# Graph ODE layer and top-two mixture of experts over batch groups

A Trainium2 kernel in raw Bass, and a series of changes to it. Each change is traced through the code, then its result is given.

The kernel propagates node features through eight Euler steps, using precomputed powers of the node and feature matrices, and then applies a router and eight experts to two batch elements per group. PE does the products and transposes, with the float32 operands of its three-matmul products split into a high and a low float32r half. ACT takes most of the high halves, the Gelu and the exponential. DVE and Pool take the low halves, normalisation and routing, and SP moves data. The expert items of group g - 1 run in the same iteration as the propagation of group g, through three scaled buffers, a ring of scs slots and eight PSUM banks that serve many purposes in turn; explicit semaphore counts per group order their reuse across engines.

## The inputs

The reference program's inputs, by name, type and shape:

~~~text
x: float32 [16, 512, 128]
adj: float32 [512, 512]
L0_gnn_alpha_train: float32 [512]
L0_gnn_w: float32 [128, 128]
L0_gnn_d: float32 [128]
L0_gnn_fc_in_w: float32 [128, 128]
L0_gnn_fc_in_b: float32 [128]
L0_ffn_router_w: float32 [8, 128]
L0_ffn_w1: float32 [8, 128, 128]
L0_ffn_b1: float32 [8, 128]
L0_ffn_w2: float32 [8, 128, 128]
L0_ffn_b2: float32 [8, 128]
~~~

## The kernel

This version passes the check below. Parts that the changes do not touch are left out, as marked.

~~~python
import concourse.bass as bass
from concourse import mybir
from contextlib import ExitStack
from math import comb as binomial
FP32 = mybir.dt.float32
F32R = mybir.dt.float32r
I32 = mybir.dt.int32
ALU = mybir.AluOpType
ACT = mybir.ActivationFunctionType
AX = mybir.AxisListType
P = 128
STEPS = 8
DT = 1.0 / STEPS
EPS = 1e-5
BABY = 3
LAG = 5
LOW_DVE = (3, 4, 8, 15)
RING = 6
def build(nc, x, adj, alpha, w, d, fc_w, fc_b, router_w, w1, b1, w2, b2, comb_rows, out):
    B, N, D = x.shape
    E = router_w.shape[0]
    NT = N // P
    GB = 2
    GROUPS = B // GB
    T = NT * GB
    ITEMS = GB * E
    W = GB * D
    C = 2 * E
    V = 5 * E
    K = STEPS + 1
    assert D == P and K == BABY * BABY and N == 512
    ctx = ExitStack()
    with ctx:
        def sb(name, shape, dt=FP32):
            return ctx.enter_context(nc.sbuf_tensor(name, shape, dt))
        def sem(name):
            return ctx.enter_context(nc.semaphore(name))
        ident = sb("ident", [P, P])
        alpha_rows = sb("alpha_rows", [NT, P])
        rows = sb("rows", [E + 2 + E, P])
        cols = sb("cols", [P, NT + E + 2 + E])
        A_COL, B1_COL, D_COL, FB_COL, RT_COL = 0, NT, NT + E, NT + E + 1, NT + E + 2
        node = sb("node", [P, 6, NT])
        ones = sb("ones", [P, P], F32R)
        dclip = sb("dclip", [P, 1])
        LT = sb("LT", [P, BABY, 2, NT, N], F32R)
        M = sb("M", [P, 2, BABY, BABY, D], F32R)
        bias = sb("bias", [P, NT, BABY, D])
        w1s = sb("w1s", [P, 2, E, D], F32R)
        w2s = sb("w2s", [P, 2, E, D], F32R)
        b2s = sb("b2s", [GB * V, GB, D], F32R)
        rts = sb("rts", [P, C], F32R)
# ... lines 53 to 59 left out
        GT = sb("GT", [P, GB, BABY, 2, N], F32R)
        y1s = GT[:, 1].rearrange("p i s n -> p (i s n)")[:, 0:2 * T * D] \
            .rearrange("p (s t b c) -> p s t b c", s=2, t=NT, b=GB)
        Q = sb("Q", [P, BABY, NT, GB, D])
# ... lines 64 to 68 left out
        SK = scr[:, 0]
# ... lines 70 to 81 left out
        combT = sb("combT", [GB * V, N], F32R)
        comb_out = sb("comb_out", [GB * V, N])
        work = sb("work", [P, 5, N])
        hid = work[:, 0:2]
        scaled = work[:, 2:5]
        Lnat = work[:, 0:4]
        w_raw = work[:, 4, 0:2 * P].rearrange("p (k c) -> p k c", c=P)
        wT = work[:, 4, 2 * P:4 * P].rearrange("p (k c) -> p k c", c=P)
        scs = sb("scs", [P, RING, 2, N], F32R)
        Lns = scs[:, 0:NT, :, :].rearrange("p r s n -> p s r n")
        y2s = scs[:, 0:NT].rearrange("p r s n -> p (r s n)")[:, 0:2 * T * D] \
            .rearrange("p (s t b c) -> p s t b c", s=2, t=NT, b=GB)
        yT = sb("yT", [P, N])
        outs = sb("outs", [P, GB, NT, D])
        b2_raw = yT[0:GB * V, :].rearrange("p (s b c) -> p s b c", s=2, c=D)
        b2_high = outs[0:GB * V, 0, 0:GB, :]
        ident_dt = outs[:, 0, GB, :]
        v2_diag = outs[:, 1]
        def rep(i):
            if i % E < 6:
                return GT[:, i // E].rearrange("p i s n -> p (i s) n")[:, i % E, :].bitcast(FP32)
            return Q[:, 1 + i // E].rearrange("p t b c -> p (t b c)").rearrange("p (r n) -> p r n", n=N)[:, i % E - 6, :]
        bank = [ctx.enter_context(nc.psum_tensor(f"bank{i}", [P, 512], FP32)) for i in range(8)]
# ... lines 105 to 149 left out
        LN_OWN = T + 2
        RT_OWN = 23
        GT_BANK = [2, 3, 0, 1]
        Y1_BANK = [2, 3, 0, 1]
        H8_BANK = [4, 5, 6, 7]
        REP_ITEMS = [0, 2, 6, 8, 14]
        Z_ITEM = 11
        UP_BANK, SUM_BANK = [4, 5, 6], [0, 1]
        X0_BANK, X0_SETUP = [0, 5], [6, 7]
        CREP_BANK, FR_BANK, V2_BANK = [1, 2, 3], [2, 0, 7], 2
        ZT_BANK, OT_BANK, LG_BANK, CT_BANK = [7, 3], [2, 6], 7, 7
        x_v = x.rearrange("(g b) (t p) c -> g b p t c", b=GB, p=P)
        out_v = out.rearrange("(g b) (t p) c -> g b p t c", b=GB, p=P)
        def of_group(v, g, b):
            return v[bass.ds(g, 1), b, :, :, :].rearrange("o p t c -> p (o t) c")
        def q_tile(i):
            return (i // 2) % GB, 2 * (i // 4) + i % 2
        def zt_part(s, b):
            return zT_next[:, s, :] if b == GB - 1 else zT[:, s, b, :]
        def wait_low(engine, h, i):
            by_dve = sum(k <= i for k in LOW_DVE)
            if i in LOW_DVE:
                engine.wait_ge(sc_lo_dve, len(LOW_DVE) * h + by_dve)
            else:
                engine.wait_ge(sc_lo_pool, (ITEMS - len(LOW_DVE)) * h + i + 1 - by_dve)
        block = ctx.enter_context(nc.Block())
        @block.sync
        def _(sp):
# ... lines 178 to 187 left out
            def store(h):
                for b in range(GB):
                    sp.wait_ge(out_add, 1 + GB * h + b + 1)
                    sp.dma_start(of_group(out_v, h, b), outs[:, b, :, :]).then_inc(out_stored, 16)
            load_x(0)
            for t in range(NT):
                sp.dma_start(Lnat[:, t, :], adj[t * P:(t + 1) * P, :]).then_inc(adj_in[t], 16)
            sp.dma_start(w_raw[:, 0, :], w).then_inc(w_in, 16)
            for k, src in ((D_COL, d), (FB_COL, fc_b)):
                sp.dma_start(rows[k - NT:k - NT + 1, :], src.rearrange("(o p) -> o p", o=1)).then_inc(rows_in, 16)
            for k, src in ((B1_COL, b1), (RT_COL, router_w)):
                sp.dma_start(rows[k - NT:k - NT + E, :], src).then_inc(rows_in, 16)
            sp.dma_start(w_raw[:, 1, :], fc_w).then_inc(fc_in, 16)
            sp.dma_start(w12_raw[:, 0], w1.rearrange("e c f -> c e f")).then_inc(w12_in, 16)
            sp.dma_start(w12_raw[:, 1], w2.rearrange("e f c -> f e c")).then_inc(w12_in, 16)
# ... lines 203 to 207 left out
            def replicate(h, k, count, b, e):
                first = rep(b * E + e)
                dst = bass.AP(first.tensor, first.offset, [list(first.ap[0]), [N, count], [1, N]])
                src = comb_rows[bass.ds(h, 1), b, e:e + count, :].rearrange("o e n -> (o e) n").partition_broadcast(P)
                sp.dma_start(dst, src).then_inc(rep_in[k], 16)
            def expert_weights(h, g=None):
                sp.wait_ge(ct_copied, h + 1)
                for b in range(GB):
# ... lines 216 to 219 left out
                else:
                    sp.wait_ge(sc_ready, ITEMS * h)
                sp.wait_ge(comb_stored, 32 * h + 32)
                replicate(h, 0, 2, 0, 0)
# ... lines 224 to 244 left out
        def _(pool):
            nc.gpsimd.memset(ident[:, :], 0.0).then_inc(pool_own, 1)
            pool.wait_ge(pool_own, 1)
            nc.gpsimd.affine_select(out=ident[:, :], in_=ident[:, :], compare_op=ALU.not_equal, fill=1.0,
# ... lines 249 to 262 left out
            def item_low(h, i):
                pool.wait_ge(sc_hi, ITEMS * h + i + 1)
                nc.gpsimd.tensor_tensor(scs[:, i % RING, 1, :], scaled[:, i % 3, :],
                                        scs[:, i % RING, 0, :].bitcast(FP32), ALU.subtract).then_inc(sc_lo_pool, 1)
# ... lines 267 to 277 left out
            def iteration(g, first=False, final=False):
                if not first:
                    residual(g - 1)
                if not final:
                    inverse_root(0, g + 1)
                pool.wait_ge(xg_copied, g + 1)
                pool.wait_ge(q_ready, T * g + T)
                nc.gpsimd.tensor_tensor(Q[:, 0], Q[:, 0], xg[:, :, :, :], ALU.add).then_inc(xq_ready, 1)
                if not final:
                    low_x0(g + 1)
                if first:
                    inverse_root(1, g)
                else:
                    for i in range(ITEMS):
                        if i not in LOW_DVE:
                            item_low(g - 1, i)
                        if i == 2:
                            inverse_root(1, g)
# ... lines 296 to 304 left out
        def _(act):
# ... lines 306 to 318 left out
            def high_x0t(g, banks=X0_BANK):
                for b in range(GB):
                    act.wait_ge(x0t_mm, GB * g + b + 1)
                    high(GT[:, b, 0, 0, :], bank[banks[b]][:, :]).then_inc(x0t_hi, 1)
            def high_gt(g, k, turn):
                act.wait_ge(gt_mm, 2 * GB * g + turn + 1)
                high(GT[:, k // 2, 1 + k % 2, 0, :], bank[GT_BANK[k]][:, :]).then_inc(gt_hi, 1)
# ... lines 326 to 330 left out
            for t in range(NT):
                act.wait_ge(adj_in[t], 16)
                nc.scalar.activation(Lnat[:, t, :], Lnat[:, t, :], ACT.Copy,
                                     scale=node[:, 3, t:t + 1]).then_inc(adj_scaled, 1)
            act.wait_ge(lnat_ready, NT)
            high(Lns[:, 0], Lnat).then_inc(lnat_hi, 1)
# ... lines 337 to 348 left out
            high_gt(0, 3, 3)
            act.wait_ge(m_sum, BABY)
            high(M[:, 0], SK.rearrange("p (j i) c -> p j i c", i=BABY)).then_inc(m_hi, 1)
            high_lt(2)
            def copy_sum(h, b):
                act.wait_ge(down_mm, ITEMS * h + E * (b + 1))
                if b:
                    act.wait_ge(ot_mm, GB * h + b)
                high(yT[:, :], bank[SUM_BANK[b]][:, :]).then_inc(yt_copied, 1)
            def high_z(g, b):
                act.wait_ge(zt_mm, GB * g + b + 1)
                high(zt_part(0, b), bank[ZT_BANK[b]][:, :]).then_inc(zt_hi, 1)
            def route_exp(h):
                act.wait_ge(rt_pre, h + 1)
                nc.scalar.activation(rt[:, 1], rt[:, 0], ACT.Exp).then_inc(rt_exp, 1)
# ... lines 364 to 372 left out
            def item_high(h, i):
                act.wait_ge(sc_ready, ITEMS * h + i + 1)
                if i >= RING:
                    act.wait_ge(down_mm, ITEMS * h + i - RING + 1)
                high(scs[:, i % RING, 0, :], scaled[:, i % 3, :]).then_inc(sc_hi, 1)
            def experts(h, g=None, more=False):
                for i in range(ITEMS):
                    act.wait_ge(up_mm, ITEMS * h + i + 1)
                    if i >= 2:
                        act.wait_ge(sc_ready, ITEMS * h + i - 1)
                    e = i % E
                    nc.scalar.activation(hid[:, i % 2, :], bank[UP_BANK[i % 3]][:, :], ACT.Gelu,
                                         bias=cols[:, B1_COL + e:B1_COL + e + 1]).then_inc(gelu_done, 1)
                    if i >= 1:
                        item_high(h, i - 1)
                    if i == Z_ITEM + 1 and g is not None:
                        high_z(g, 0)
                    if i == Z_ITEM + 2:
                        if g is not None:
                            high_z(g, 1)
                        copy_sum(h, 0)
                item_high(h, ITEMS - 1)
                if g is not None:
                    route_exp(g)
                if more:
                    high_x0t(g + 1)
                copy_sum(h, 1)
            def iteration(g, first=False, final=False):
                if not first:
                    move_zt(g - 1)
                    high_gt(g, 3, 3)
                for p in range(2):
                    act.wait_ge(q_ready, T * g + NT * (p + 1))
                    high(y2s[:, 0, 2 * p:2 * p + 2], Q[:, 2, 2 * p:2 * p + 2]).then_inc(y2_hi, 1)
                    if p == 0 and not first:
                        copy_comb(g - 1)
                if not final:
                    high_x0(g + 1)
                for t in range(NT):
                    act.wait_ge(y1_add, NT * g + t + 1)
                    high(y1s[:, 0, t], y1[:, t]).then_inc(y1_hi, 1)
                if not final:
                    copy_x(g + 1)
                if first:
                    high_x0t(g + 1)
                    for k in range(2):
                        high_gt(g + 1, k, k)
                    high_z(g, 0)
                    high_gt(g + 1, 2, 2)
                    high_z(g, 1)
                    route_exp(g)
                else:
                    experts(g - 1, g, not final)
                    if not final:
                        for k in range(3):
                            high_gt(g + 1, k, k)
            iteration(0, first=True)
            with act.Fori(1, GROUPS - 1) as g:
                iteration(g)
            iteration(GROUPS - 1, final=True)
            move_zt(GROUPS - 1)
            copy_comb(GROUPS - 1)
            experts(GROUPS - 1)
        @block.vector
        def _(dve):
            v = nc.vector
            def low(dst, src, hi):
                return v.tensor_tensor(dst, src, hi.bitcast(FP32), ALU.subtract)
            def ln_stats(n, g, src, t):
                v.bn_stats(bn[:, n, t, :], src[:, t // GB, t % GB, :]).then_inc(ln_own[n], 1)
            def ln_var(n, g):
                mean_e, mean_o = bn[:, n, :, 1], bn[:, n, :, 4]
                dve.wait_ge(ln_own[n], LN_OWN * g + T)
                v.tensor_tensor(mv[:, n, 1, :], mean_e, mean_o, ALU.subtract)
                v.tensor_tensor(mv[:, n, 2, :], bn[:, n, :, 2], bn[:, n, :, 5], ALU.add)
                v.tensor_tensor(mv[:, n, 0, :], mean_e, mean_o, ALU.add).then_inc(ln_own[n], 1)
                dve.wait_ge(ln_own[n], LN_OWN * g + T + 1)
                v.tensor_tensor(mv[:, n, 1, :], mv[:, n, 1, :], mv[:, n, 1, :], ALU.mult)
                v.tensor_scalar(mv[:, n, 0, :], mv[:, n, 0, :], 0.5, None, ALU.mult)
                v.tensor_scalar(mv[:, n, 2, :], mv[:, n, 2, :], 1.0 / D, EPS, ALU.mult, ALU.add).then_inc(ln_own[n], 1)
                dve.wait_ge(ln_own[n], LN_OWN * g + T + 2)
                v.scalar_tensor_tensor(out=ve[:, n, :], in0=mv[:, n, 1, :], scalar=0.25, in1=mv[:, n, 2, :],
                                       op0=ALU.mult, op1=ALU.add).then_inc(ln_ve[n], 1)
            def ln_scale(n, dst, src, t):
                return v.tensor_scalar(dst[:, t // GB, t % GB, :], src[:, t // GB, t % GB, :],
                                       mv[:, n, 0, t:t + 1], rstd[:, n, t:t + 1], ALU.subtract, ALU.mult)
            def norm_x_stats(g, b):
                dve.wait_ge(x_in[b], 16 * g + 16)
                for t in range(NT):
                    ln_stats(0, g, xn, t * GB + b)
# ... lines 463 to 469 left out
            own = [0]
            def step(ins):
                own[0] += 1
                ins.then_inc(set_own, 1)
                dve.wait_ge(set_own, own[0])
            def low_lt(k, tiles=range(NT)):
                for a in tiles:
                    dve.wait_ge(lt_hi, NT * k + a + 1)
                    low(LT[:, k, 1, a, :], bank[4 + a][:, :], LT[:, k, 0, a, :]).then_inc(lt_lo, 1)
            def low_x0t(g, b, banks=X0_BANK):
                dve.wait_ge(x0t_hi, GB * g + b + 1)
                low(GT[:, b, 0, 1, :], bank[banks[b]][:, :], GT[:, b, 0, 0, :]).then_inc(x0t_lo, 1)
            def low_gt(g, k, turn):
                dve.wait_ge(gt_hi, 2 * GB * g + turn + 1)
                low(GT[:, k // 2, 1 + k % 2, 1, :], bank[GT_BANK[k]][:, :],
                    GT[:, k // 2, 1 + k % 2, 0, :]).then_inc(gt_lo, 1)
            def power_out(n, first, count, src):
                dve.wait_ge(pow_mm, n)
                v.tensor_copy(Rp[:, first - 1:first - 1 + count, :],
                              src[:, 0:count * P].rearrange("p (k c) -> p k c", c=P)).then_inc(pow_ready, 1)
            dve.wait_ge(rows_t, 1)
            v.tensor_copy(cols[:, 0:NT], bank[0][:, 0:NT]).then_inc(cols_ready, 1)
            dve.wait_ge(sig_exp, 1)
            step(v.tensor_scalar(node[:, 1, :], node[:, 0, :], 1.0, None, ALU.add))
            step(v.reciprocal(node[:, 2, :], node[:, 1, :]))
            v.tensor_scalar(node[:, 3, :], node[:, 2, :], DT * 0.5, None, ALU.mult).then_inc(node_ready, 1)
            step(v.tensor_scalar(node[:, 0, :], node[:, 2, :], -DT * 0.5, 1.0 - DT, ALU.mult, ALU.add))
            for b in range(GB):
                norm_x_stats(0, b)
            ln_var(0, 0)
            dve.wait_ge(pool_const, 1)
            def diagonal(t):
                dve.wait_ge(adj_scaled, t + 1)
                diag = Lnat[:, t, t * P:(t + 1) * P]
                v.scalar_tensor_tensor(out=diag, in0=ident[:, :], scalar=node[:, 0, t:t + 1],
                                       in1=diag, op0=ALU.mult, op1=ALU.add).then_inc(lnat_ready, 1)
            for t in range(NT):
                diagonal(t)
            norm_x_scale(0, 0, 1)
            low_lt(0, [0])
            for b in range(GB):
                dve.wait_ge(x0_hi, b + 1)
                low(x0s[:, 1, :, b], x0[:, :, b], x0s[:, 0, :, b]).then_inc(x0_lo, 1)
                low_lt(0, [b + 1])
            low_lt(0, range(GB + 1, NT))
            dve.wait_ge(rows_t, 2)
            dve.wait_ge(w_t, 1)
            v.tensor_copy(cols[:, NT:], bank[1][:, 2 * P:2 * P + E + 2 + E]).then_inc(cols_ready, 1)
            dve.wait_ge(cols_ready, 2)
            step(v.tensor_scalar(dclip[:, :], cols[:, D_COL:D_COL + 1], 0.0, 1.0, ALU.max, ALU.min))
            v.tensor_copy(wT[:, 0, :], bank[1][:, 0:P])
            v.tensor_scalar(wT[:, 1, :], bank[1][:, 0:P], dclip[:, :], None, ALU.mult).then_inc(wt_ready, 1)
            v.tensor_scalar(ident_dt, ident[:, :], DT, None, ALU.mult)
            v.tensor_scalar(ones[:, :], ident[:, :], 0.0, 1.0, ALU.mult, ALU.add).then_inc(ones_ready, 1)
            dve.wait_ge(weff_mm, 1)
            v.tensor_scalar(Rp[:, 0, :], bank[1][:, P:2 * P], DT, None, ALU.mult).then_inc(pow_ready, 1)
            low_gt(0, 0, 0)
            low_gt(0, 2, 1)
            power_out(1, 2, 1, bank[3])
            for b in range(GB):
                low_x0t(0, b, X0_SETUP)
            step(v.tensor_reduce(node[:, 4, :], Lnat, AX.X, ALU.add))
            power_out(2, 3, 2, bank[3])
            low_lt(1, [0])
            power_out(3, 5, 4, bank[1])
            def sum_powers(i):
                for k in range(STEPS - i):
                    last = v.scalar_tensor_tensor(out=SK[:, k, :], in0=Rp[:, i - 1, :], scalar=DT * binomial(k + i, i),
                                                  in1=ident_dt if i == 1 else SK[:, k, :],
                                                  op0=ALU.mult, op1=ALU.add)
                step(last)
            dve.wait_ge(pow_ready, 4)
            sum_powers(1)
            low_lt(1, [1])
            sum_powers(2)
            low_lt(1, [2])
            for c in range(BABY):
                dve.wait_ge(crep_mm, c + 1)
                for r in range(BABY):
                    k = STEPS - (BABY * c + r)
                    last = v.tensor_scalar(crep[:, k, :], bank[CREP_BANK[c]][:, r * D:(r + 1) * D],
                                           float(binomial(STEPS, k)), None, ALU.mult)
                last.then_inc(crep_ready, 1)
            sum_powers(3)
            low_lt(1, [3])
            for i in range(4, STEPS):
                sum_powers(i)
            step(v.tensor_copy(rts[:, 0:E], cols[:, RT_COL:RT_COL + E]))
            low(rts[:, E:C], cols[:, RT_COL:RT_COL + E], rts[:, 0:E])
            dve.wait_ge(b2_in, 16 * 4 * GB)
            step(v.tensor_copy(b2_high.bitcast(F32R), b2_raw[:, 1]))
            step(v.tensor_tensor(b2_high, b2_raw[:, 1], b2_high, ALU.subtract))
            step(v.tensor_copy(b2s[:, :, :], b2_raw[:, 0]))
            v.tensor_tensor(b2s[:, :, :], b2s[:, :, :].bitcast(FP32), b2_high, ALU.add).then_inc(small_ready, 1)
            for c in range(BABY):
                dve.wait_ge(fr_mm, c + 1)
                for r in range(BABY):
                    k = STEPS - (BABY * c + r)
                    src = bank[FR_BANK[c]][:, r * D:(r + 1) * D]
                    if k == STEPS:
                        last = v.tensor_copy(SK[:, k, :], src)
                    else:
                        last = v.scalar_tensor_tensor(out=SK[:, k, :], in0=src, scalar=float(binomial(STEPS, k)),
                                                      in1=ident_dt if k == STEPS - 1 else SK[:, k, :],
                                                      op0=ALU.mult, op1=ALU.add)
                last.then_inc(m_sum, 1)
                if c > 0:
                    low_gt(0, 2 * c - 1, 1 + c)
            dve.wait_ge(m_hi, 1)
            low(M[:, 1], SK.rearrange("p (j i) c -> p j i c", i=BABY), M[:, 0]).then_inc(m_lo, 1)
            low_lt(2, [0])
            def bias_term(i):
                cj = crep.rearrange("p (j i) c -> p j i c", i=BABY)
                for t in range(NT):
                    last = v.scalar_tensor_tensor(out=bias[:, t], in0=cj[:, :, i, :], scalar=node[:, 3 + i, t:t + 1],
                                                  in1=cj[:, :, 0, :] if i == 1 else bias[:, t],
                                                  op0=ALU.mult, op1=ALU.add)
                step(last)
            dve.wait_ge(crep_ready, BABY)
            bias_term(1)
            dve.wait_ge(v2_mm, 1)
            v.tensor_tensor(v2_diag, bank[V2_BANK][:, :].rearrange("p (t c) -> p t c", c=P),
                            ident[:, :].unsqueeze(1).to_broadcast([P, NT, P]), ALU.mult).then_inc(v2_read, 1)
            dve.wait_ge(v2_read, 1)
            step(v.tensor_reduce(node[:, 5, :], v2_diag, AX.X, ALU.add))
            bias_term(2)
            low_lt(2, range(1, NT))
            def route(h):
                def per_token(k):
                    return rm[:, k, :].unsqueeze(2).to_broadcast([P, T, E])
                def twice(a):
                    return a.unsqueeze(2).to_broadcast([P, T, 2, E])
                def largest(prob, k):
                    return [
                        lambda: v.tensor_reduce(rm[:, k, :], prob, AX.X, ALU.max),
                        lambda: v.tensor_tensor(rt[:, 5], prob, per_token(k), ALU.is_equal),
                        lambda: v.tensor_tensor(rt[:, 5], rt[:, 5], rank[:, :, :], ALU.mult),
                        lambda: v.tensor_reduce(rm[:, 9, :], rt[:, 5], AX.X, ALU.max),
                    ]
                lg = bank[LG_BANK][:, 0:T * C].rearrange("p (t s e) -> p t e s", s=2, e=E)
                before_exp = [
                    lambda: v.tensor_reduce(rt[:, 2], lg, AX.X, ALU.add),
                    lambda: v.tensor_reduce(rm[:, 0, :], rt[:, 2], AX.X, ALU.max),
                ]
                after_exp = [
                    lambda: v.tensor_reduce(rm[:, 1, :], rt[:, 1], AX.X, ALU.add),
                    lambda: v.reciprocal(rm[:, 2, :], rm[:, 1, :]),
                    lambda: v.tensor_tensor(rt[:, 0], rt[:, 1], per_token(2), ALU.mult),
                    *largest(rt[:, 0], 3),
                    lambda: v.tensor_tensor(rt[:, 3], rt[:, 5], per_token(9), ALU.is_equal),
                    lambda: v.scalar_tensor_tensor(out=rt[:, 2], in0=rt[:, 3], scalar=-2.0, in1=rt[:, 0],
                                                   op0=ALU.mult, op1=ALU.add),
                    *largest(rt[:, 2], 4),
                    lambda: v.tensor_tensor(rt[:, 4], rt[:, 5], per_token(9), ALU.is_equal),
                    lambda: v.tensor_tensor(rt[:, 3], rt[:, 3], rt[:, 4], ALU.add),
                    lambda: v.tensor_tensor(rm[:, 5, :], rm[:, 3, :], rm[:, 4, :], ALU.add),
                    lambda: v.tensor_scalar(rm[:, 6, :], rm[:, 5, :], 1e-12, None, ALU.max),
                    lambda: v.reciprocal(rm[:, 7, :], rm[:, 6, :]),
                    lambda: v.tensor_tensor(rt[:, 5], rt[:, 3], rt[:, 0], ALU.mult),
                    lambda: v.tensor_tensor(rt[:, 4], rt[:, 5], per_token(7), ALU.mult),
                    lambda: v.tensor_copy(cc[:, :, 0:4:2, :].bitcast(F32R), twice(rt[:, 4])),
                ]
                assert len(before_exp) + len(after_exp) == RT_OWN, len(before_exp) + len(after_exp)
                def step(n):
                    (before_exp + after_exp)[n]().then_inc(rt_own, 1)
                    dve.wait_ge(rt_own, RT_OWN * h + n + 1)
                def start():
                    dve.wait_ge(lg_mm, h + 1)
                    for n in range(len(before_exp)):
                        step(n)
                    v.tensor_tensor(rt[:, 0], rt[:, 2], per_token(0), ALU.subtract).then_inc(rt_pre, 1)
                def go_on(part, parts=4):
                    if part == 0:
                        dve.wait_ge(rt_exp, h + 1)
                    n, m = len(before_exp), len(after_exp)
                    for k in range(n + m * part // parts, n + m * (part + 1) // parts):
                        step(k)
                    if part == parts - 1:
                        v.tensor_copy(cc[:, :, 4, :], rt[:, 4])
                        v.tensor_tensor(cc[:, :, 1:4:2, :], twice(rt[:, 4]), cc[:, :, 0:4:2, :],
                                        ALU.subtract).then_inc(comb_ready, 1)
                return start, go_on
            def low_z(g, b):
                dve.wait_ge(zt_hi, GB * g + b + 1)
                low(zt_part(1, b), bank[ZT_BANK[b]][:, :], zt_part(0, b)).then_inc(zt_lo, 1)
            def add_out(h, b):
                dve.wait_ge(ot_mm, GB * h + b + 1)
                dve.wait_ge(res_ready, h + 1)
                dve.wait_ge(out_stored, 1 + 32 * h)
                v.tensor_tensor(outs[:, b, :, :], bank[OT_BANK[b]][:, :].rearrange("p (t c) -> p t c", c=D),
                                res[:, :, b, :], ALU.add).then_inc(out_add, 1)
            def scale_item(h, i):
                dve.wait_ge(gelu_done, ITEMS * h + i + 1)
                if i in REP_ITEMS:
                    dve.wait_ge(rep_in[REP_ITEMS.index(i)], 16 * h + 16)
                if i >= 3:
                    wait_low(dve, h, i - 3)
                v.tensor_tensor(scaled[:, i % 3, :], hid[:, i % 2, :], rep(i),
                                ALU.mult).then_inc(sc_ready, 1)
            def item_low(h, i):
                dve.wait_ge(sc_hi, ITEMS * h + i + 1)
                low(scs[:, i % RING, 1, :], scaled[:, i % 3, :], scs[:, i % RING, 0, :]).then_inc(sc_lo_dve, 1)
            def norm_x1(g, part):
                if part in (1, 2):
                    if part == 1:
                        dve.wait_ge(x1_add, NT * g + NT)
                    for t in range(4 * part - 4, 4 * part):
                        ln_stats(1, g, x1, t)
# ... lines 678 to 686 left out
            def experts(h, g=None, more=False):
                for i in range(ITEMS):
                    scale_item(h, i)
                    if i - 1 in LOW_DVE:
                        item_low(h, i - 1)
                    if g is not None:
                        norm_x1(g, i)
                    if i in (Z_ITEM + 1, Z_ITEM + 2) and g is not None:
                        low_z(g, i - Z_ITEM - 1)
                if ITEMS - 1 in LOW_DVE:
                    item_low(h, ITEMS - 1)
                add_out(h, 0)
                if g is not None:
                    route_start, route_on = route(g)
                    route_start()
                if more:
                    for b in range(GB):
                        low_x0t(g + 1, b)
                    route_on(0)
                    low_gt(g + 1, 0, 0)
                elif g is not None:
                    for part in range(4):
                        route_on(part)
                add_out(h, 1)
                if more:
                    low_gt(g + 1, 1, 1)
                    route_on(1)
                    low_gt(g + 1, 2, 2)
            def iteration(g, first=False, final=False):
                _, route_on = route(g - 1)
                if not final:
# ... lines 718 to 729 left out
                for i in range(T):
                    b, t = q_tile(i)
                    dve.wait_ge(q_mm, T * g + i + 1)
                    src = bank[GT_BANK[i % 4]][:, 0:BABY * D].rearrange("p (j c) -> p j c", c=D)
                    v.tensor_tensor(Q[:, :, t, b, :], src, bias[:, t], ALU.add).then_inc(q_ready, 1)
                    if not first and i < 2:
                        route_on(2 + i)
# ... lines 737 to 743 left out
                def low_y1(t):
                    dve.wait_ge(y1_hi, NT * g + t + 1)
                    low(y1s[:, 1, t], y1[:, t], y1s[:, 0, t]).then_inc(y1_lo, 1)
                for t in range(NT):
                    dve.wait_ge(y1_mm, NT * g + t + 1)
                    if t == 0:
                        dve.wait_ge(y2_lo, 2 * g + 2)
                    v.tensor_tensor(y1[:, t], bank[Y1_BANK[t]][:, 0:W].rearrange("p (b c) -> p b c", c=D),
                                    Q[:, 1, t], ALU.add).then_inc(y1_add, 1)
                    if t >= 1:
                        low_y1(t - 1)
                low_y1(NT - 1)
                dve.wait_ge(xq_ready, g + 1)
                for t in range(NT):
                    dve.wait_ge(h8_mm, NT * g + t + 1)
                    v.tensor_tensor(x1[:, t], bank[H8_BANK[t]][:, 0:W].rearrange("p (b c) -> p b c", c=D),
                                    Q[:, 0, t], ALU.add).then_inc(x1_add, 1)
                    if first:
                        dve.wait_ge(x1_add, NT * g + t + 1)
                        for tb in (2 * t, 2 * t + 1):
                            ln_stats(1, g, x1, tb)
# ... lines 765 to 787 left out
        def _(pe):
            def mm3(dst, wh, wl, xh, xl, start, stop):
                pe.matmul(dst, wh, xh, start=start, stop=False)
                pe.matmul(dst, wh, xl, start=False, stop=False)
                return pe.matmul(dst, wl, xh, start=False, stop=stop)
# ... lines 793 to 798 left out
            def nodes_product(k):
                for t in range(NT):
                    nodes_product_tile(k, t)
            def transpose_x0(b, banks=X0_BANK):
                for t in range(NT):
                    last = pe.transpose(bank[banks[b]][:, t * P:(t + 1) * P], x0[:, t, b, :], ident[:, :])
                last.then_inc(x0t_mm, 1)
# ... lines 806 to 832 left out
            R = E + 2 + E
# ... lines 834 to 850 left out
            pe.matmul(bank[1][:, :], Rp[:, 3, :], Rp[:, 0:4, :], start=True, stop=True).then_inc(pow_mm, 1)
            pe.wait_ge(x0t_lo, GB)
            power_tile(1, 2)
            pe.wait_ge(pow_ready, 4)
            pe.wait_ge(gt_lo, 1)
            for c in range(BABY):
                times_powers(bank[CREP_BANK[c]], cols[:, FB_COL:FB_COL + 1].to_broadcast([P, P]), c).then_inc(crep_mm, 1)
            power_tile(1, 3)
            def feature_powers(c):
                times_powers(bank[FR_BANK[c]], w_raw[:, 1, :], c).then_inc(fr_mm, 1)
            pe.wait_ge(fc_in, 16)
            pe.wait_ge(crep_ready, 2)
            feature_powers(0)
            pe.wait_ge(gt_lo, 2)
            feature_powers(1)
            pe.wait_ge(lt_lo, 2 * NT)
            pe.wait_ge(crep_ready, BABY)
            nodes_product(1)
            nodes_product(3)
            feature_powers(2)
            for a in range(NT):
                if a == NT - 1:
                    pe.wait_ge(m_sum, BABY)
                power_tile(2, a)
                if a == 0:
                    pe.wait_ge(m_sum, 1)
                    pe.wait_ge(ones_ready, 1)
                    for m in range(NT):
                        for s in range(2):
                            last = pe.matmul(bank[V2_BANK][:, :], ones[:, :], LT[:, 1, s, m, :],
                                             start=(m == 0 and s == 0), stop=(m == NT - 1 and s == 1))
                    last.then_inc(v2_mm, 1)
            def horner(src, banks, done, ready, parts):
                for tiles, count in parts:
# ... lines 885 to 893 left out
            def logits(h):
                pe.wait_ge(zt_lo, GB * h + GB)
                for t in range(T):
                    for s in range(2):
                        c = slice((t // GB) * P, (t // GB + 1) * P)
                        last = pe.matmul(bank[LG_BANK][:, t * C:(t + 1) * C], zt_part(s, t % GB)[:, c], rts[:, :],
                                         start=(s == 0), stop=(s == 1))
                last.then_inc(lg_mm, 1)
# ... lines 902 to 907 left out
            def transpose_z(g, b):
                pe.wait_ge(z_ready, g + 1)
                for t in range(NT):
                    last = pe.transpose(bank[ZT_BANK[b]][:, t * P:(t + 1) * P], z[:, t, b, :], ident[:, :])
                last.then_inc(zt_mm, 1)
            def transpose_out(h, b):
                pe.wait_ge(yt_copied, GB * h + b + 1)
                for t in range(NT):
                    last = pe.transpose(bank[OT_BANK[b]][:, t * P:(t + 1) * P], yT[:, t * P:(t + 1) * P], ident[:, :])
                last.then_inc(ot_mm, 1)
            def experts(h, g=None, more=False):
                for s in range(ITEMS + LAG):
                    if s < ITEMS:
                        b, e = s // E, s % E
                        if s >= 3:
                            pe.wait_ge(gelu_done, ITEMS * h + s - 2)
                        elif g is not None:
                            pe.wait_ge(x1_add, NT * g + s + 1)
                        elif UP_BANK[s] in OT_BANK:
                            pe.wait_ge(out_add, 1 + GB * h)
                        if s == E:
                            pe.wait_ge(zt_moved, h + 1)
                        mm3(bank[UP_BANK[s % 3]][:, :], w1s[:, 0, e, :], w1s[:, 1, e, :],
                            zT[:, 0, b, :], zT[:, 1, b, :], True, True).then_inc(up_mm, 1)
                        if e == LAG - 1:
                            pe.matmul(bank[SUM_BANK[b]][:, :], b2s[:, b, :], combT[:, :], start=True, stop=False)
                    if s == Z_ITEM and g is not None:
                        transpose_z(g, 0)
                    if s == Z_ITEM + 1 and g is not None:
                        transpose_z(g, 1)
                    if s == ITEMS - 1 and g is not None:
                        logits(g)
                    if s == ITEMS and more:
                        pe.wait_ge(x0_ready, g + 2)
                        transpose_x0(0)
                    if s == ITEMS + 1 and more:
                        pe.wait_ge(gelu_done, ITEMS * h + ITEMS - 2)
                        transpose_x0(1)
                    i = s - LAG
                    if i >= 0:
                        b, e = i // E, i % E
                        wait_low(pe, h, i)
                        mm3(bank[SUM_BANK[b]][:, :], w2s[:, 0, e, :], w2s[:, 1, e, :],
                            scs[:, i % RING, 0, :], scs[:, i % RING, 1, :], False, e == E - 1).then_inc(down_mm, 1)
                    if s == ITEMS - 1:
                        transpose_out(h, 0)
                if more:
                    pe.wait_ge(x0_lo, GB * (g + 1) + GB)
                    pe.wait_ge(out_add, 1 + GB * h + 1)
                    nodes_product(0)
                transpose_out(h, 1)
                if more:
                    nodes_product(1)
                    pe.wait_ge(x0t_lo, GB * g + 2 * GB)
                    nodes_product(2)
            def iteration(g, first=False, final=False):
                if not first:
                    nodes_product(3)
                else:
                    pe.wait_ge(m_lo, 1)
                    pe.wait_ge(v2_read, 1)
                for i in range(T):
                    b, t = q_tile(i)
                    if i in (0, 2):
                        pe.wait_ge(gt_lo, 2 * GB * g + (2 * GB if first else 2 * b + 2))
                    if i >= 4:
                        pe.wait_ge(q_ready, T * g + i - 3)
                    dst = bank[GT_BANK[i % 4]][:, 0:BABY * D]
                    c = slice(t * P, (t + 1) * P)
                    for k in range(BABY):
                        last = mm3(dst, GT[:, b, k, 0, c], GT[:, b, k, 1, c], M[:, 0, :, k, :], M[:, 1, :, k, :],
                                   k == 0, k == BABY - 1)
                    last.then_inc(q_mm, 1)
                    if i == NT - 1 and not first:
                        transpose_comb(g - 1)
                if first:
                    pe.wait_ge(lt_lo, BABY * NT)
                    pe.wait_ge(small_ready, 1)
                for tiles, t in horner(y2s, Y1_BANK, y1_mm, y2_lo, [((0, 1), 2 * g + 1), ((2, 3), 2 * g + 2)]):
                    if tiles[0] == 0:
                        pe.wait_ge(q_ready, T * g + NT + t + 1)
                if not first:
                    pe.wait_ge(ct_high, g)
                for _ in horner(y1s, H8_BANK, h8_mm, y1_lo,
                                [((0,), NT * g + 1), ((1,), NT * g + 2), ((2, 3), NT * g + 4)]):
                    pass
                if first:
                    pe.wait_ge(x0_ready, g + 2)
                    transpose_x0(0)
                    pe.wait_ge(x1_add, NT * g + 2)
                    transpose_x0(1)
                    pe.wait_ge(x0_lo, GB * (g + 2))
                    nodes_product(0)
                    nodes_product(1)
                    transpose_z(g, 0)
                    pe.wait_ge(x0t_lo, GB * (g + 2))
                    nodes_product(2)
                    pe.wait_ge(gt_lo, 2 * GB * (g + 1) + 2)
                    transpose_z(g, 1)
                    logits(g)
                else:
                    experts(g - 1, g, not final)
            iteration(0, first=True)
            with pe.Fori(1, GROUPS - 1) as g:
                iteration(g)
# ... lines 1013 to 1016 left out
_INS = ['x', 'adj', 'L0_gnn_alpha_train', 'L0_gnn_w', 'L0_gnn_d', 'L0_gnn_fc_in_w', 'L0_gnn_fc_in_b',
        'L0_ffn_router_w', 'L0_ffn_w1', 'L0_ffn_b1', 'L0_ffn_w2', 'L0_ffn_b2']
def kernel(**inputs):
# ... lines 1020 to 1025 left out
    for name in _INS:
        a = _np.ascontiguousarray(inputs[name])
        arrays[f"in_{name}_dram"] = a
        args.append(nc.dram_tensor(f"in_{name}_dram", a.shape, _mybir.dt.from_np(a.dtype), kind="ExternalInput").ap())
    shape = arrays["in_x_dram"].shape
    E, (B, N) = inputs["L0_ffn_router_w"].shape[0], shape[0:2]
    args.append(nc.dram_tensor("comb_rows", (B // 2, 2, E, N), _mybir.dt.float32, kind="Internal").ap())
    args.append(nc.dram_tensor("out_0_dram", shape, _mybir.dt.float32, kind="ExternalOutput").ap())
# ... lines 1034 to 1037 left out
~~~

## The check

Each version is built for the chip and then run in the instruction-level simulator with its race detector on. The run must end, and the outputs must be finite and agree with the reference within bounds. A version can fail by a data race (a PSUM bank conflict among them), a semaphore race, a deadlock, NaN or inf, wrong values, a read of memory that it has not written, or a refusal by the build. The simulator fills memory that was never written with NaN and refuses most reads of bytes that still belong to an earlier tile.

## Change 1, to the kernel above

~~~diff
--- before.py
+++ after.py
@@ -13,9 +13,9 @@
 DT = 1.0 / STEPS
 EPS = 1e-5
 BABY = 3
-LAG = 5
-LOW_DVE = (3, 4, 8, 15)
-RING = 6
+LAG = 4
+LOW_DVE = (0, 3, 4, 8, 12)
+RING = 5
 def build(nc, x, adj, alpha, w, d, fc_w, fc_b, router_w, w1, b1, w2, b2, comb_rows, out):
     B, N, D = x.shape
     E = router_w.shape[0]
@@ -36,6 +36,7 @@
         def sem(name):
             return ctx.enter_context(nc.semaphore(name))
         ident = sb("ident", [P, P])
+        ident_dt = sb("ident_dt", [P, P])
         alpha_rows = sb("alpha_rows", [NT, P])
         rows = sb("rows", [E + 2 + E, P])
         cols = sb("cols", [P, NT + E + 2 + E])
@@ -43,6 +44,8 @@
         node = sb("node", [P, 6, NT])
         ones = sb("ones", [P, P], F32R)
         dclip = sb("dclip", [P, 1])
+        w_raw = sb("w_raw", [P, 2, P])
+        wT = sb("wT", [P, 2, P])
         LT = sb("LT", [P, BABY, 2, NT, N], F32R)
         M = sb("M", [P, 2, BABY, BABY, D], F32R)
         bias = sb("bias", [P, NT, BABY, D])
@@ -85,8 +88,6 @@
         hid = work[:, 0:2]
         scaled = work[:, 2:5]
         Lnat = work[:, 0:4]
-        w_raw = work[:, 4, 0:2 * P].rearrange("p (k c) -> p k c", c=P)
-        wT = work[:, 4, 2 * P:4 * P].rearrange("p (k c) -> p k c", c=P)
         scs = sb("scs", [P, RING, 2, N], F32R)
         Lns = scs[:, 0:NT, :, :].rearrange("p r s n -> p s r n")
         y2s = scs[:, 0:NT].rearrange("p r s n -> p (r s n)")[:, 0:2 * T * D] \
@@ -95,7 +96,6 @@
         outs = sb("outs", [P, GB, NT, D])
         b2_raw = yT[0:GB * V, :].rearrange("p (s b c) -> p s b c", s=2, c=D)
         b2_high = outs[0:GB * V, 0, 0:GB, :]
-        ident_dt = outs[:, 0, GB, :]
         v2_diag = outs[:, 1]
         def rep(i):
             if i % E < 6:
@@ -519,7 +519,7 @@
             step(v.tensor_scalar(dclip[:, :], cols[:, D_COL:D_COL + 1], 0.0, 1.0, ALU.max, ALU.min))
             v.tensor_copy(wT[:, 0, :], bank[1][:, 0:P])
             v.tensor_scalar(wT[:, 1, :], bank[1][:, 0:P], dclip[:, :], None, ALU.mult).then_inc(wt_ready, 1)
-            v.tensor_scalar(ident_dt, ident[:, :], DT, None, ALU.mult)
+            v.tensor_scalar(ident_dt[:, :], ident[:, :], DT, None, ALU.mult)
             v.tensor_scalar(ones[:, :], ident[:, :], 0.0, 1.0, ALU.mult, ALU.add).then_inc(ones_ready, 1)
             dve.wait_ge(weff_mm, 1)
             v.tensor_scalar(Rp[:, 0, :], bank[1][:, P:2 * P], DT, None, ALU.mult).then_inc(pow_ready, 1)
@@ -535,7 +535,7 @@
             def sum_powers(i):
                 for k in range(STEPS - i):
                     last = v.scalar_tensor_tensor(out=SK[:, k, :], in0=Rp[:, i - 1, :], scalar=DT * binomial(k + i, i),
-                                                  in1=ident_dt if i == 1 else SK[:, k, :],
+                                                  in1=ident_dt[:, :] if i == 1 else SK[:, k, :],
                                                   op0=ALU.mult, op1=ALU.add)
                 step(last)
             dve.wait_ge(pow_ready, 4)
@@ -570,7 +570,7 @@
                         last = v.tensor_copy(SK[:, k, :], src)
                     else:
                         last = v.scalar_tensor_tensor(out=SK[:, k, :], in0=src, scalar=float(binomial(STEPS, k)),
-                                                      in1=ident_dt if k == STEPS - 1 else SK[:, k, :],
+                                                      in1=ident_dt[:, :] if k == STEPS - 1 else SK[:, k, :],
                                                       op0=ALU.mult, op1=ALU.add)
                 last.then_inc(m_sum, 1)
                 if c > 0:
@@ -949,7 +949,7 @@
                         wait_low(pe, h, i)
                         mm3(bank[SUM_BANK[b]][:, :], w2s[:, 0, e, :], w2s[:, 1, e, :],
                             scs[:, i % RING, 0, :], scs[:, i % RING, 1, :], False, e == E - 1).then_inc(down_mm, 1)
-                    if s == ITEMS - 1:
+                    if s == E + LAG + 3:
                         transpose_out(h, 0)
                 if more:
                     pe.wait_ge(x0_lo, GB * (g + 1) + GB)
~~~

The change sets LAG to 4 and RING to 5, gives DVE items 0, 3, 4, 8 and 12 of the low split, moves ident_dt, w_raw and wT into buffers of their own, and ties transpose_out(h, 0) to LAG. Two things are to be checked: whether item_high refills each scs slot only after its down matmul without a wait cycle, and whether wait_low's counts match the DVE and Pool shares.

An scs slot is 2 x 512 four-byte values, 4096 bytes per partition, so RING at 5 frees 4096 while the three new buffers take 512 + 1024 + 1024 = 2560. Items 0 to 4 wait, through sc_ready and the Gelu, for an up product of their own group, which PE issues after its earlier reads of scs. From i = 5, item_high(h, i) waits for `down_mm` at 16h + i - 4, the product of item i - 5, the slot's last reader. PE issues it in step i - 1. ACT reaches item_high(h, i) after the Gelu of item i + 1, whose up product is in step i + 1; for item 15 it follows up product 15, and step 14 is needed. The Trainium skill's TensorE page has matmuls complete in program order, so the count is already there and no circle closes.

LOW_DVE holds five items, and Pool's loop takes 1, 2, 5, 6, 7, 9, 10, 11, 13, 14, 15. For item 12, wait_low asks 5h + 5 of sc_lo_dve, DVE's fifth. For item 13 it asks 11h + 9 of sc_lo_pool, Pool's ninth, and for item 15 11h + 11. DVE issues the low half of item k after scale_item(h, k + 1), ahead of scale_item(h, k + 3), which needs it.

E + LAG + 3 is 15, so transpose_out(h, 0) keeps its step.

Verdict: it passes the check.

Result: the version passed the check.

## Change 2, on top of change 1

~~~diff
--- before.py
+++ after.py
@@ -153,7 +153,7 @@
         Y1_BANK = [2, 3, 0, 1]
         H8_BANK = [4, 5, 6, 7]
         REP_ITEMS = [0, 2, 6, 8, 14]
-        Z_ITEM = 11
+        Z_ITEM = 10
         UP_BANK, SUM_BANK = [4, 5, 6], [0, 1]
         X0_BANK, X0_SETUP = [0, 5], [6, 7]
         CREP_BANK, FR_BANK, V2_BANK = [1, 2, 3], [2, 0, 7], 2
@@ -540,9 +540,9 @@
                 step(last)
             dve.wait_ge(pow_ready, 4)
             sum_powers(1)
+            low_lt(1, [0])
+            sum_powers(2)
             low_lt(1, [1])
-            sum_powers(2)
-            low_lt(1, [2])
             for c in range(BABY):
                 dve.wait_ge(crep_mm, c + 1)
                 for r in range(BABY):
@@ -550,10 +550,14 @@
                     last = v.tensor_scalar(crep[:, k, :], bank[CREP_BANK[c]][:, r * D:(r + 1) * D],
                                            float(binomial(STEPS, k)), None, ALU.mult)
                 last.then_inc(crep_ready, 1)
+            low_lt(1, [2])
             sum_powers(3)
             low_lt(1, [3])
             for i in range(4, STEPS):
                 sum_powers(i)
+            dve.wait_ge(v2_mm, 1)
+            v.tensor_reduce(node[:, 5, :], bank[0][:, BABY * D:BABY * D + 2 * NT].rearrange("p (t s) -> p t s", s=2),
+                            AX.X, ALU.add).then_inc(v2_read, 1)
             step(v.tensor_copy(rts[:, 0:E], cols[:, RT_COL:RT_COL + E]))
             low(rts[:, E:C], cols[:, RT_COL:RT_COL + E], rts[:, 0:E])
             dve.wait_ge(b2_in, 16 * 4 * GB)
@@ -575,25 +579,18 @@
                 last.then_inc(m_sum, 1)
                 if c > 0:
                     low_gt(0, 2 * c - 1, 1 + c)
-            dve.wait_ge(m_hi, 1)
-            low(M[:, 1], SK.rearrange("p (j i) c -> p j i c", i=BABY), M[:, 0]).then_inc(m_lo, 1)
-            low_lt(2, [0])
-            def bias_term(i):
-                cj = crep.rearrange("p (j i) c -> p j i c", i=BABY)
+            dve.wait_ge(v2_read, 1)
+            dve.wait_ge(crep_ready, BABY)
+            cj = crep.rearrange("p (j i) c -> p j i c", i=BABY)
+            for i in (1, 2):
                 for t in range(NT):
                     last = v.scalar_tensor_tensor(out=bias[:, t], in0=cj[:, :, i, :], scalar=node[:, 3 + i, t:t + 1],
                                                   in1=cj[:, :, 0, :] if i == 1 else bias[:, t],
                                                   op0=ALU.mult, op1=ALU.add)
                 step(last)
-            dve.wait_ge(crep_ready, BABY)
-            bias_term(1)
-            dve.wait_ge(v2_mm, 1)
-            v.tensor_tensor(v2_diag, bank[V2_BANK][:, :].rearrange("p (t c) -> p t c", c=P),
-                            ident[:, :].unsqueeze(1).to_broadcast([P, NT, P]), ALU.mult).then_inc(v2_read, 1)
-            dve.wait_ge(v2_read, 1)
-            step(v.tensor_reduce(node[:, 5, :], v2_diag, AX.X, ALU.add))
-            bias_term(2)
-            low_lt(2, range(1, NT))
+            dve.wait_ge(m_hi, 1)
+            low(M[:, 1], SK.rearrange("p (j i) c -> p j i c", i=BABY), M[:, 0]).then_inc(m_lo, 1)
+            low_lt(2)
             def route(h):
                 def per_token(k):
                     return rm[:, k, :].unsqueeze(2).to_broadcast([P, T, E])
@@ -660,8 +657,8 @@
                                 res[:, :, b, :], ALU.add).then_inc(out_add, 1)
             def scale_item(h, i):
                 dve.wait_ge(gelu_done, ITEMS * h + i + 1)
-                if i in REP_ITEMS:
-                    dve.wait_ge(rep_in[REP_ITEMS.index(i)], 16 * h + 16)
+                if i % E in (0, 6):
+                    dve.wait_ge(rep_in[2 * (i // E) + (i % E) // 6], 16 * h + 16)
                 if i >= 3:
                     wait_low(dve, h, i - 3)
                 v.tensor_tensor(scaled[:, i % 3, :], hid[:, i % 2, :], rep(i),
@@ -693,9 +690,8 @@
                         norm_x1(g, i)
                     if i in (Z_ITEM + 1, Z_ITEM + 2) and g is not None:
                         low_z(g, i - Z_ITEM - 1)
-                if ITEMS - 1 in LOW_DVE:
-                    item_low(h, ITEMS - 1)
-                add_out(h, 0)
+                    if i == ITEMS - 1:
+                        add_out(h, 0)
                 if g is not None:
                     route_start, route_on = route(g)
                     route_start()
@@ -935,7 +931,7 @@
                         transpose_z(g, 0)
                     if s == Z_ITEM + 1 and g is not None:
                         transpose_z(g, 1)
-                    if s == ITEMS - 1 and g is not None:
+                    if s == ITEMS - 2 and g is not None:
                         logits(g)
                     if s == ITEMS and more:
                         pe.wait_ge(x0_ready, g + 2)
@@ -949,7 +945,7 @@
                         wait_low(pe, h, i)
                         mm3(bank[SUM_BANK[b]][:, :], w2s[:, 0, e, :], w2s[:, 1, e, :],
                             scs[:, i % RING, 0, :], scs[:, i % RING, 1, :], False, e == E - 1).then_inc(down_mm, 1)
-                    if s == E + LAG + 3:
+                    if s == E + LAG + 2:
                         transpose_out(h, 0)
                 if more:
                     pe.wait_ge(x0_lo, GB * (g + 1) + GB)
~~~

The change reorders DVE's setup, takes node[:, 5] from bank[0] ahead of the m_sum loop, waits on rep_in by a new index, and runs the z, logits and transpose_out steps earlier. Two things are to be checked: whether PE can raise v2_mm, with those bank[0] columns written, before any m_sum, and whether each rep_in wait in scale_item covers the replicate that fills rep(i).

PE raises v2_mm only after `pe.wait_ge(m_sum, 1)`. DVE now waits on v2_mm ahead of the loop that raises m_sum, so each engine would wait for the other. Those products also write bank[V2_BANK], which is bank[2], while the new tensor_reduce reads columns 384 to 391 of bank[0].

`replicate(h, 0, 2, 0, 0)` fills items 0 and 1 under rep_in[0]. With `i % E in (0, 6)`, scale_item(h, 2) has no wait on rep_in of its own and reads rep(2) after DVE has awaited only rep_in[0] in that group.

Both faults come after a miscount in setup. DVE already calls low_lt(1, [0]) before power_out(3, 5, 4, bank[1]), and the diff adds a second call after sum_powers(1). lt_lo holds 4 from LT[:, 0], and tiles 0, 0, 1, 2 bring it to 8. So `pe.wait_ge(lt_lo, 2 * NT)` passes after low_lt(1, [2]), which has awaited lt_hi only to 7. ACT's write of LT[:, 1, 0, 3] is the eighth, and nodes_product(1) reads that tile with nothing between them: a data race. It is met first, because lt_lo 8 and crep_ready 3 precede DVE's wait on v2_mm, and PE's wait on m_sum follows nodes_product(1).

Verdict: it fails with a data race.

Result: the version failed with a data race.

~~~text
RaceCondition: Single-core race (core 0)
READ(LT) without proper synchronization with prior op WRITE(LT) which is Activation instruction #21, but this READ is only synchronized with Activation instructions through #20.
Prior Instruction I-434 : ACT Activation wait:S[lt_mm]>=8 out=[dt.float32r@LT_set+5632:[[12288, 128], [1, 512]]] in=[dt.float32@bank7_set:[[512, 128], [1, 512]], 0, 1, 0] func=ActivationFunctionType.Copy  update:S[lt_hi]++1
Current Instruction I-2161 :  PE Matmult out=[dt.float32@bank3_set:[[512, 128], [1, 512]]] in=[dt.float32r@LT_set+5632:[[12288, 128], [1, 512]], dt.float32r@x0s_set+768:[[2048, 128], [1, 128]]] start_tensor_calc=False stop_tensor_calc=False tile_size=(128, 128) tile_position=(0, 0) 
~~~

## Change 3, on top of change 1

~~~diff
--- before.py
+++ after.py
@@ -14,7 +14,7 @@
 EPS = 1e-5
 BABY = 3
 LAG = 4
-LOW_DVE = (0, 3, 4, 8, 12)
+LOW_DVE = (0, 3, 4, 8, 15)
 RING = 5
 def build(nc, x, adj, alpha, w, d, fc_w, fc_b, router_w, w1, b1, w2, b2, comb_rows, out):
     B, N, D = x.shape
@@ -417,15 +417,16 @@
                     high_x0t(g + 1)
                     for k in range(2):
                         high_gt(g + 1, k, k)
-                    high_z(g, 0)
-                    high_gt(g + 1, 2, 2)
-                    high_z(g, 1)
+                    for b in range(GB):
+                        high_z(g, b)
                     route_exp(g)
                 else:
                     experts(g - 1, g, not final)
                     if not final:
-                        for k in range(3):
-                            high_gt(g + 1, k, k)
+                        high_gt(g + 1, 0, 0)
+                    route_exp(g)
+                    if not final:
+                        high_gt(g + 1, 1, 1)
             iteration(0, first=True)
             with act.Fori(1, GROUPS - 1) as g:
                 iteration(g)
@@ -487,24 +488,30 @@
                 dve.wait_ge(pow_mm, n)
                 v.tensor_copy(Rp[:, first - 1:first - 1 + count, :],
                               src[:, 0:count * P].rearrange("p (k c) -> p k c", c=P)).then_inc(pow_ready, 1)
+            norm_x_stats(0, 0)
             dve.wait_ge(rows_t, 1)
-            v.tensor_copy(cols[:, 0:NT], bank[0][:, 0:NT]).then_inc(cols_ready, 1)
+            v.tensor_copy(cols[:, :], bank[0][:, 0:NT + E + 2 + E]).then_inc(cols_ready, 1)
+            dve.wait_ge(cols_ready, 1)
+            step(v.tensor_scalar(dclip[:, :], cols[:, D_COL:D_COL + 1], 0.0, 1.0, ALU.max, ALU.min))
             dve.wait_ge(sig_exp, 1)
             step(v.tensor_scalar(node[:, 1, :], node[:, 0, :], 1.0, None, ALU.add))
             step(v.reciprocal(node[:, 2, :], node[:, 1, :]))
             v.tensor_scalar(node[:, 3, :], node[:, 2, :], DT * 0.5, None, ALU.mult).then_inc(node_ready, 1)
             step(v.tensor_scalar(node[:, 0, :], node[:, 2, :], -DT * 0.5, 1.0 - DT, ALU.mult, ALU.add))
-            for b in range(GB):
-                norm_x_stats(0, b)
-            ln_var(0, 0)
+            norm_x_stats(0, 1)
             dve.wait_ge(pool_const, 1)
             def diagonal(t):
                 dve.wait_ge(adj_scaled, t + 1)
                 diag = Lnat[:, t, t * P:(t + 1) * P]
                 v.scalar_tensor_tensor(out=diag, in0=ident[:, :], scalar=node[:, 0, t:t + 1],
                                        in1=diag, op0=ALU.mult, op1=ALU.add).then_inc(lnat_ready, 1)
-            for t in range(NT):
+            diagonal(0)
+            ln_var(0, 0)
+            for t in range(1, NT):
                 diagonal(t)
+            dve.wait_ge(w_t, 1)
+            v.tensor_copy(wT[:, 0, :], bank[1][:, 0:P])
+            v.tensor_scalar(wT[:, 1, :], bank[1][:, 0:P], dclip[:, :], None, ALU.mult).then_inc(wt_ready, 1)
             norm_x_scale(0, 0, 1)
             low_lt(0, [0])
             for b in range(GB):
@@ -512,20 +519,14 @@
                 low(x0s[:, 1, :, b], x0[:, :, b], x0s[:, 0, :, b]).then_inc(x0_lo, 1)
                 low_lt(0, [b + 1])
             low_lt(0, range(GB + 1, NT))
-            dve.wait_ge(rows_t, 2)
-            dve.wait_ge(w_t, 1)
-            v.tensor_copy(cols[:, NT:], bank[1][:, 2 * P:2 * P + E + 2 + E]).then_inc(cols_ready, 1)
-            dve.wait_ge(cols_ready, 2)
-            step(v.tensor_scalar(dclip[:, :], cols[:, D_COL:D_COL + 1], 0.0, 1.0, ALU.max, ALU.min))
-            v.tensor_copy(wT[:, 0, :], bank[1][:, 0:P])
-            v.tensor_scalar(wT[:, 1, :], bank[1][:, 0:P], dclip[:, :], None, ALU.mult).then_inc(wt_ready, 1)
-            v.tensor_scalar(ident_dt[:, :], ident[:, :], DT, None, ALU.mult)
-            v.tensor_scalar(ones[:, :], ident[:, :], 0.0, 1.0, ALU.mult, ALU.add).then_inc(ones_ready, 1)
             dve.wait_ge(weff_mm, 1)
             v.tensor_scalar(Rp[:, 0, :], bank[1][:, P:2 * P], DT, None, ALU.mult).then_inc(pow_ready, 1)
+            v.tensor_scalar(ident_dt[:, :], ident[:, :], DT, None, ALU.mult)
+            power_out(1, 2, 1, bank[3])
             low_gt(0, 0, 0)
+            power_out(2, 3, 2, bank[3])
             low_gt(0, 2, 1)
-            power_out(1, 2, 1, bank[3])
+            power_out(3, 5, 4, bank[1])
             for b in range(GB):
                 low_x0t(0, b, X0_SETUP)
             step(v.tensor_reduce(node[:, 4, :], Lnat, AX.X, ALU.add))
~~~

The change gives DVE item 15 instead of 12, rearranges ACT's high_gt and route_exp calls, and reorders DVE's setup, copying cols from bank[0] at once and dropping the write of ones. Two things are to be checked: whether ones is written and ones_ready raised before PE's V2_BANK matmuls, and whether ACT makes every high_gt call whose gt_hi count low_gt awaits in each group.

The removed line that wrote ones also raised ones_ready. PE keeps `pe.wait_ge(ones_ready, 1)` ahead of the V2_BANK products, so they are left without their release, and DVE's wait on v2_mm with them.

For group g + 1, low_gt(g + 1, 2, 2) awaits gt_hi at 4(g + 1) + 3. ACT now calls high_gt for k = 0 and 1 at the end of an iteration and for k = 3 at the start of the next; k = 2 is gone in both branches. Three increments a group fall short of four. route_exp(g) also runs twice in the loop, since ACT's experts already calls it.

These lie behind an early line of DVE's setup. `v.tensor_copy(cols[:, :], bank[0][:, 0:NT + E + 2 + E])` reads 4 + 8 + 2 + 8 = 22 columns once rows_t is 1. In the version it starts from, that count released 4 columns of bank[0], and the other 18 came from bank[1] at column 256 after rows_t 2. The diff changes no PE line, so columns 4 to 21 of bank[0] are read unwritten. By the Trainium skill's PSUM page a chip would return zeros in a fresh process, or an earlier kernel's leftovers, there, giving wrong biases and router weights.

Verdict: it reads memory that it has not written, or goes out of bounds.

Result: the version read memory that it had not written, or went out of bounds.

~~~text
RuntimeError: Attempt to read data for psum tensor bank0 (id: 1) accessed memory that's partially uninitialized
~~~

## Change 4, on top of change 1

~~~diff
--- before.py
+++ after.py
@@ -14,7 +14,7 @@
 EPS = 1e-5
 BABY = 3
 LAG = 4
-LOW_DVE = (0, 3, 4, 8, 12)
+LOW_DVE = (0, 3, 4, 8, 15)
 RING = 5
 def build(nc, x, adj, alpha, w, d, fc_w, fc_b, router_w, w1, b1, w2, b2, comb_rows, out):
     B, N, D = x.shape
@@ -941,7 +941,7 @@
                         pe.wait_ge(x0_ready, g + 2)
                         transpose_x0(0)
                     if s == ITEMS + 1 and more:
-                        pe.wait_ge(gelu_done, ITEMS * h + ITEMS - 2)
+                        pe.wait_ge(gelu_done, ITEMS * h + ITEMS - 1)
                         transpose_x0(1)
                     i = s - LAG
                     if i >= 0:
@@ -949,7 +949,7 @@
                         wait_low(pe, h, i)
                         mm3(bank[SUM_BANK[b]][:, :], w2s[:, 0, e, :], w2s[:, 1, e, :],
                             scs[:, i % RING, 0, :], scs[:, i % RING, 1, :], False, e == E - 1).then_inc(down_mm, 1)
-                    if s == E + LAG + 3:
+                    if s == E + LAG + 1:
                         transpose_out(h, 0)
                 if more:
                     pe.wait_ge(x0_lo, GB * (g + 1) + GB)
@@ -957,15 +957,15 @@
                     nodes_product(0)
                 transpose_out(h, 1)
                 if more:
+                    pe.wait_ge(out_add, 1 + GB * h + GB)
                     nodes_product(1)
-                    pe.wait_ge(x0t_lo, GB * g + 2 * GB)
-                    nodes_product(2)
             def iteration(g, first=False, final=False):
                 if not first:
+                    pe.wait_ge(x0t_lo, GB * g + GB)
+                    nodes_product(2)
                     nodes_product(3)
                 else:
                     pe.wait_ge(m_lo, 1)
-                    pe.wait_ge(v2_read, 1)
                 for i in range(T):
                     b, t = q_tile(i)
                     if i in (0, 2):
@@ -994,16 +994,13 @@
                 if first:
                     pe.wait_ge(x0_ready, g + 2)
                     transpose_x0(0)
-                    pe.wait_ge(x1_add, NT * g + 2)
+                    pe.wait_ge(x1_add, NT * g + 1)
                     transpose_x0(1)
                     pe.wait_ge(x0_lo, GB * (g + 2))
                     nodes_product(0)
                     nodes_product(1)
-                    transpose_z(g, 0)
-                    pe.wait_ge(x0t_lo, GB * (g + 2))
-                    nodes_product(2)
-                    pe.wait_ge(gt_lo, 2 * GB * (g + 1) + 2)
-                    transpose_z(g, 1)
+                    for b in range(GB):
+                        transpose_z(g, b)
                     logits(g)
                 else:
                     experts(g - 1, g, not final)
~~~

The change gives DVE item 15 instead of 12, runs transpose_out(h, 0) earlier, moves nodes_product(2) into the next iteration, and alters several PE waits, removing that on v2_read. Two things are to be checked: whether DVE has read V2_BANK before the first q_mm products overwrite bank[2], and whether ACT can reach high_z(g, 1) in the first iteration before PE waits on zt_lo in logits.

V2_BANK is 2, and so is GT_BANK[0], the bank of the first q_mm products. DVE reads bank[2] in the tensor_tensor that writes v2_diag and raises v2_read. With the wait on v2_read removed, PE enters iteration(0) with `pe.wait_ge(m_lo, 1)` and, for i = 0, gt_lo at 4. DVE raises the fourth gt_lo in the m_sum loop and m_lo by the write of M[:, 1]. After that it still issues low_lt(2, [0]) and the four instructions of bias_term(1), and only then the read of bank[2]. Neither count covers that read, so PE's matmul into bank[2] and DVE's read are unordered: a data race on the bank.

ACT's first iteration runs high_z(g, 0), then high_gt(g + 1, 2, 2), then high_z(g, 1). That high_gt waits for gt_mm at 7, group 1's third product, and nodes_product(2) now stands in iteration(1). PE reaches it only after logits(0), which awaits zt_lo 2, hence low_z(0, 1), hence high_z(0, 1), behind the waiting high_gt. This circle is a second fault. The race is met first, because the q products open iteration(0) and logits closes it.

Verdict: it fails with a data race.

Result: the version failed with a data race.

~~~text
PsumBankConflict: PSUM bank conflict (core 0): PE WRITE(bank2) and the earlier DVE READ(bank2) both use PSUM bank 2, partitions 0-31, and nothing orders them: the earlier instruction is DVE instruction #118 and engine PE is only synchronized with DVE instructions through #112. Two engines may not access one 2048-byte PSUM bank within the same 32-partition quadrant at the same time, reads included and whether or not their bytes overlap (here partitions 0-127 on DVE and 0-127 on PE): the bank is one single-ported RAM per partition and the hardware does not arbitrate. On trn2 the NEFF runs to completion and NRT reports TRAINIUM_NC_ERROR_TYPE_PSUM_COLLISION (NRT_EXEC_COMPLETED_WITH_ERR, code 1004), a colliding read can return corrupted data and a colliding Activation or DVE write is mostly dropped; measured for every pairing of a PE write, an Activation read or write and a DVE read or write in one block, clean across quadrants and across banks. Order the two with a semaphore wait, or put them on different banks. (neuron-cc's scheduler fences such pairs, in a pass concourse does not run; Tile serializes the accesses to each PSUM bank.)
[cut]
~~~
